# A change to a kernel

A Trainium2 kernel in raw Bass. Each change is traced through the code before it is run; then its result is given, and at the end why.

## The inputs

From the reference program:

~~~python
kernel_name = 'mk_cond_resid_d4_seqx_r4_5e9815'
~~~

The reference program's inputs, by name, type and shape:

~~~text
x: float32 [64, 64, 256]
cond_1024: float32 [64, 256]
L0_cond_Wx: float32 [256, 256]
L0_cond_Wh: float32 [256, 256]
L0_cond_b: float32 [256]
L1_cond_WQ_w: float32 [256, 1024]
L1_cond_WQ_b: float32 [1024]
L1_cond_WK_w: float32 [256, 1024]
L1_cond_WK_b: float32 [1024]
L1_cond_WV_w: float32 [256, 1024]
L1_cond_WV_b: float32 [1024]
L1_cond_WO_w: float32 [1024, 256]
L1_cond_WO_b: float32 [256]
L2_cond_Wx: float32 [256, 1024]
L2_cond_Wh: float32 [256, 1024]
L2_cond_b: float32 [1024]
L3_cond_Wx: float32 [256, 256]
L3_cond_Wh: float32 [256, 256]
L3_cond_b: float32 [256]
~~~

## The kernel

This version passes the check below.

~~~python
from contextlib import ExitStack
import concourse.bass as bass
from concourse import mybir
N, T, D = 64, 64, 256
HEADS, HEAD_DIM = 16, 64
E = HEADS * HEAD_DIM
P = 128
KT = D // P
F = E // P
PER_TILE = HEAD_DIM // F
STEPS = 4
C = STEPS * N
CHUNKS = T // STEPS
SLOTS = 8
J = 4
WIN = (STEPS + 2) * N
KRING, XRING = 4, 3
RNN0 = 1
SPLIT = 8
KEYS = 9
PAD = 17
SCORES = 18
HEADSUM = 26
SHIFT = 27
EXP = 28
NORM = 29
MIX = 30
ATTSPLIT = 31
OUTPROJ = 32
X2 = 40
LSTM = 42
HIDDEN = 43
RNN3 = 51
LAST = RNN3 + 2 * (STEPS - 1)
DEPTH = LAST // SLOTS
SM = 7
ADDS = F - 1
B_RNN0, B_LSTM, B_RNN3, B_Q, B_K, B_V, B_O, B_END = 0, 2, 10, 12, 20, 28, 36, 38
def sequence_stack_kernel(nc, x_in, cond_in, bias_in, ones_in, rnn0_in, rnn3_in, lstm_x_in, lstm_h_in,
                          wq_in, wk_in, wv_in, wo_in, out):
    f32, f32r = mybir.dt.float32, mybir.dt.float32r
    ALU, ACT = mybir.AluOpType, mybir.ActivationFunctionType
    ctx = ExitStack()
    with ctx:
        def sb(name, shape, dt=f32):
            return ctx.enter_context(nc.sbuf_tensor(name, [P, *shape], dt))
        def bank(name, banks=1):
            return ctx.enter_context(nc.psum_tensor(name, [P, banks * 512], f32))
        def sem(name):
            return ctx.enter_context(nc.semaphore(name))
        X = sb("X", [KT, T * N])
        rnn_w = [sb("rnn0_w", [2, KT, D]), sb("rnn3_w", [2, KT, D])]
        lstm_wx = sb("lstm_wx", [KT, 4 * D])
        lstm_wh = sb("lstm_wh", [KT, 4 * D])
        wq = [sb("wq_hi", [KT, F, P], f32r), sb("wq_lo", [KT, F, P], f32r)]
        wk = [sb("wk_hi", [KT, F, P], f32r), sb("wk_lo", [KT, F, P], f32r)]
        wo = [sb("wo_hi", [F, D], f32r), sb("wo_lo", [F, D], f32r)]
        bias = sb("bias", [B_END])
        half_bias = sb("half_bias", [6])
        ones = sb("head_ones", [P])
        keys = sb("keys", [KRING, F, WIN])
        relay_k = sb("relay_k", [F, N])
        relay_v = sb("relay_v", [F, N])
        x1_hi = sb("x1_hi", [XRING, KT, C], f32r)
        x1_lo = sb("x1_lo", [XRING, KT, C], f32r)
        prod = sb("prod", [2, J, C])
        score = sb("score", [J, C])
        W = sb("W", [J, C])
        pair = sb("pair", [2, C])
        single = sb("single", [C])
        alpha = sb("alpha", [J, C])
        mix = sb("mix", [J, C])
        att = sb("att", [2, C])
        att_hi = sb("att_hi", [2, C], f32r)
        att_lo = sb("att_lo", [2, C], f32r)
        h = [sb("h0", [2, KT, N]), sb("h3", [2, KT, N])]
        h2 = sb("h2", [2, KT, N])
        gates = sb("gates", [F, N])
        cell = sb("cell", [KT, N])
        room = keys[:, 2:4].rearrange("p a f w -> p (a f w)")
        stage_k = room[:, 0:KT * E].rearrange("p (k f m) -> p k f m", k=KT, f=F)
        stage_v = room[:, KT * E:2 * KT * E].rearrange("p (k f m) -> p k f m", k=KT, f=F)
        stage_q = room[:, 2 * KT * E:3 * KT * E].rearrange("p (k f m) -> p k f m", k=KT, f=F)
        stage_o = prod[:].rearrange("p a j c -> p (a j c)").rearrange("p (f m) -> p f m", f=F)
        ps_rnn = [bank("ps_rnn0"), bank("ps_rnn3")]
        ps_lstm = bank("ps_lstm")
        ps_q = bank("ps_q")
        ps_k = bank("ps_k")
        ps_s = bank("ps_s", 2)
        ps_o = bank("ps_o")
        ld_first = sem("ld_first")
        ld_x = [sem(f"ld_x{i}") for i in range(4)]
        ld_k, ld_v, ld_q, ld_o = sem("ld_k"), sem("ld_v"), sem("ld_q"), sem("ld_o")
        ld_ones, ld_lstm, ld_rnn3 = sem("ld_ones"), sem("ld_lstm"), sem("ld_rnn3")
        ld_relay = sem("ld_relay")
        X_LOADS = [(0, 1), (1, 2), (2, 6), (6, CHUNKS)]
        w_hi = sem("w_hi")
        w_lo = sem("w_lo")
        relay_mm = sem("relay_mm")
        relay_done = sem("relay_done")
        padded = sem("padded")
        half_done = sem("half_done")
        rnn_mm = [sem("rnn0_mm"), sem("rnn3_mm")]
        lstm_mm = sem("lstm_mm")
        k_mm, q_mm, o_mm = sem("k_mm"), sem("q_mm"), sem("o_mm")
        s_mm = sem("s_mm")
        rnn_h = [sem("rnn0_h"), sem("rnn3_h")]
        gates_done, tanh_c = sem("gates_done"), sem("tanh_c")
        k_done = sem("k_done")
        s_copied, exp_done = sem("s_copied"), sem("exp_done")
        x1_hi_done, att_hi_done = sem("x1_hi_done"), sem("att_hi_done")
        x1_done, x3_done, x4_done = sem("x1_done"), sem("x3_done"), sem("x4_done")
        x1_lo_done, x2_done = sem("x1_lo_done"), sem("x2_done")
        prod_done, mix_done, att_lo_done = sem("prod_done"), sem("mix_done"), sem("att_lo_done")
        softmax = sem("softmax")
        cell_chain = sem("cell_chain")
        h2_done = sem("h2_done")
        score_add = sem("score_add")
        mix_pair = sem("mix_pair")
        att_done = sem("att_done")
        stored = sem("stored")
        def wait(eng, semaphore, value):
            if not isinstance(value, int) or value > 0:
                eng.wait_ge(semaphore, value)
        def place(rnd, slot, offset):
            if (offset - slot) % SLOTS:
                return None
            chunk = rnd - (offset - slot) // SLOTS
            return chunk if not isinstance(chunk, int) or 0 <= chunk < CHUNKS else None
        def rounds(eng, one_round):
            for rnd in range(DEPTH + 1):
                one_round(rnd)
            with eng.Fori(DEPTH + 1, CHUNKS) as rnd:
                one_round(rnd)
            for rnd in range(CHUNKS, CHUNKS + DEPTH + 1):
                one_round(rnd)
        def columns(chunk, step=0, steps=STEPS):
            return bass.ds(chunk * C + step * N, steps * N)
        def window(ring, f):
            a = keys[:, ring, f, 0:C]
            return bass.AP(tensor=a.tensor, offset=a.offset, ap=[a.ap[0], [N, 3], [1, C]])
        def over_steps(a):
            return a.unsqueeze(1).broadcast_to([P, STEPS, N])
        def by_step(a):
            return a.rearrange("p (s n) -> p s n", n=N)
        block = ctx.enter_context(nc.Block())
        @block.sync
        def _(sp):
            def load_x(i):
                a, b = X_LOADS[i]
                sp.dma_start(X[:, :, a * C:b * C], x_in[:, :, a * C:b * C]).then_inc(ld_x[i], 16)
            load_x(0)
            sp.dma_start(rnn_w[0][:], rnn0_in).then_inc(ld_first, 16)
            sp.dma_start(h[0][:, 1], cond_in).then_inc(ld_first, 16)
            sp.dma_start(bias[:], bias_in).then_inc(ld_first, 16)
            load_x(1)
            sp.dma_start(h[1][:, 1], cond_in).then_inc(ld_relay, 16)
            sp.dma_start(stage_k, wk_in).then_inc(ld_k, 16)
            sp.dma_start(stage_v, wv_in).then_inc(ld_v, 16)
            sp.dma_start(stage_q, wq_in).then_inc(ld_q, 16)
            load_x(2)
            sp.dma_start(stage_o, wo_in).then_inc(ld_o, 16)
            sp.dma_start(ones[:], ones_in).then_inc(ld_ones, 16)
            load_x(3)
            sp.dma_start(h2[:, 1], cond_in).then_inc(ld_lstm, 16)
            sp.dma_start(lstm_wx[:], lstm_x_in).then_inc(ld_lstm, 16)
            sp.dma_start(lstm_wh[:], lstm_h_in).then_inc(ld_lstm, 16)
            sp.dma_start(rnn_w[1][:], rnn3_in).then_inc(ld_rnn3, 16)
            with sp.Fori(0, CHUNKS) as c:
                sp.wait_ge(x4_done, STEPS * c + STEPS)
                sp.dma_start(out[:, :, columns(c)], X[:, :, columns(c)]).then_inc(stored, 16)
            sp.wait_ge(stored, 16 * CHUNKS)
        @block.gpsimd
        def _(pool):
            def add_scores(c, f):
                if f == 0:
                    return
                wait(pool, prod_done, F * c + f + 1)
                if f == 1:
                    wait(pool, s_mm, c)
                    first = prod[:, 0]
                else:
                    wait(pool, score_add, ADDS * c + f - 1)
                    first = score[:]
                nc.gpsimd.tensor_tensor(score[:], first, prod[:, f % 2], ALU.add).then_inc(score_add, 1)
            def add_mix(c, f):
                wait(pool, mix_done, F * c + f + 1)
                nc.gpsimd.tensor_tensor(mix[:, 0:2], mix[:, 0:2], mix[:, 2:4], ALU.add).then_inc(mix_pair, 1)
                wait(pool, att_lo_done, F * c + f - 1)
                wait(pool, mix_pair, F * c + f + 1)
                nc.gpsimd.tensor_tensor(att[:, f % 2], mix[:, 0], mix[:, 1], ALU.add).then_inc(att_done, 1)
            def one_round(rnd):
                for slot in range(SLOTS):
                    for f in range(F):
                        c = place(rnd, slot, SCORES + f)
                        if c is not None:
                            add_scores(c, f)
                    for f in range(F):
                        c = place(rnd, slot, MIX + f)
                        if c is not None:
                            add_mix(c, f)
            rounds(pool, one_round)
        @block.scalar
        def _(act):
            def split_weights(stage, parts, loaded):
                act.wait_ge(loaded, 16)
                nc.scalar.activation(parts[0][:], stage, ACT.Copy).then_inc(w_hi, 1)
            def split_x1(c):
                wait(act, x1_done, STEPS * c + STEPS)
                wait(act, q_mm, F * (c - XRING + 1))
                nc.scalar.activation(x1_hi[:, c % XRING], X[:, :, columns(c)], ACT.Copy).then_inc(x1_hi_done, 1)
            def keep_keys(c, f):
                if f == 0 and isinstance(c, int) and c == 1:
                    act.wait_ge(w_lo, 2)
                    act.wait_ge(relay_mm, 1)
                wait(act, k_mm, F * c + f + 1)
                wait(act, mix_done, F * (c - KRING + 1) + f + 1)
                b = bias[:, B_K + f:B_K + f + 1]
                nxt = not isinstance(c, int) or c + 1 < CHUNKS
                prv = not isinstance(c, int) or c > 0
                if nxt:
                    nc.scalar.activation(keys[:, (c + 1) % KRING, f, 0:N], ps_k[:, C - N:C], ACT.Identity, bias=b)
                if prv:
                    nc.scalar.activation(keys[:, (c + KRING - 1) % KRING, f, WIN - N:WIN], ps_k[:, 0:N],
                                         ACT.Identity, bias=b)
                nc.scalar.activation(keys[:, c % KRING, f, N:WIN - N], ps_k[:, 0:C],
                                     ACT.Identity, bias=b).then_inc(k_done, 1)
            def rnn_step(layer, c, s):
                wait(act, rnn_mm[layer], STEPS * c + s + 1)
                wait(act, (x1_done, x4_done)[layer], STEPS * c + s - 1)
                b0 = (B_RNN0, B_RNN3)[layer]
                for m in range(KT):
                    last = nc.scalar.activation(h[layer][:, s % 2, m], ps_rnn[layer][:, m * N:(m + 1) * N],
                                                ACT.Tanh, bias=bias[:, b0 + m:b0 + m + 1])
                last.then_inc(rnn_h[layer], 1)
            def lstm_gates(c, s):
                if s == 0 and isinstance(c, int) and c == 0:
                    act.wait_ge(half_done, 1)
                wait(act, lstm_mm, STEPS * c + s + 1)
                wait(act, h2_done, STEPS * c + s)
                for m in range(F):
                    a = ps_lstm[:, m * N:(m + 1) * N]
                    if m < 6:
                        last = nc.scalar.activation(gates[:, m], a, ACT.Tanh, bias=half_bias[:, m:m + 1], scale=0.5)
                    else:
                        last = nc.scalar.activation(gates[:, m], a, ACT.Tanh,
                                                    bias=bias[:, B_LSTM + m:B_LSTM + m + 1])
                last.then_inc(gates_done, 1)
            def lstm_tanh_c(c, s):
                wait(act, cell_chain, 4 * (STEPS * c + s + 1))
                nc.scalar.activation(gates[:, 6:8], cell[:], ACT.Tanh).then_inc(tanh_c, 1)
            def copy_scores(c):
                wait(act, s_mm, c + 1)
                wait(act, softmax, SM * c)
                nc.scalar.activation(W[:].rearrange("p j c -> p (j c)"), ps_s[:], ACT.Copy).then_inc(s_copied, 1)
            def exponentials(c):
                wait(act, softmax, SM * c + 3)
                nc.scalar.activation(W[:], W[:], ACT.Exp, scale=float(HEAD_DIM) ** -0.5).then_inc(exp_done, 1)
            def split_att(c, f):
                wait(act, att_done, F * c + f + 1)
                wait(act, o_mm, F * c + f - 1)
                nc.scalar.activation(att_hi[:, f % 2], att[:, f % 2], ACT.Copy).then_inc(att_hi_done, 1)
            def one_round(rnd):
                if isinstance(rnd, int) and rnd == 1:
                    split_weights(stage_k, wk, ld_k)
                    split_weights(stage_q, wq, ld_q)
                if isinstance(rnd, int) and rnd == 2:
                    split_weights(stage_o, wo, ld_o)
                for slot in range(SLOTS):
                    c = place(rnd, slot, SPLIT)
                    if c is not None:
                        split_x1(c)
                    for s in range(STEPS):
                        c = place(rnd, slot, HIDDEN + 2 * s)
                        if c is not None:
                            lstm_tanh_c(c, s)
                    for s in range(STEPS):
                        c = place(rnd, slot, RNN0 + 2 * s)
                        if c is not None:
                            rnn_step(0, c, s)
                        c = place(rnd, slot, RNN3 + 2 * s)
                        if c is not None:
                            rnn_step(1, c, s)
                    for f in range(F):
                        c = place(rnd, slot, KEYS + f)
                        if c is not None:
                            keep_keys(c, f)
                    for s in range(STEPS):
                        c = place(rnd, slot, LSTM + 2 * s)
                        if c is not None:
                            lstm_gates(c, s)
                    c = place(rnd, slot, HEADSUM)
                    if c is not None:
                        copy_scores(c)
                    c = place(rnd, slot, EXP)
                    if c is not None:
                        exponentials(c)
                    for f in range(F):
                        c = place(rnd, slot, ATTSPLIT + f)
                        if c is not None:
                            split_att(c, f)
            rounds(act, one_round)
        @block.vector
        def _(dve):
            def split_weights(stage, parts, n):
                dve.wait_ge(w_hi, n)
                nc.vector.tensor_tensor(parts[1][:], stage, parts[0][:].bitcast(f32), ALU.subtract).then_inc(w_lo, 1)
            def relay():
                dve.wait_ge(relay_mm, 1)
                for dst, b, half in ((relay_k, B_K, 0), (relay_v, B_V, 1)):
                    last = nc.vector.tensor_tensor(
                        dst[:], ps_s[:, half * 512:(half + 1) * 512].rearrange("p (f n) -> p f n", n=N),
                        bias[:, b:b + F].unsqueeze(2).broadcast_to([P, F, N]), ALU.add)
                last.then_inc(relay_done, 1)
            def add_hidden(hidden, c, s, done):
                xs = X[:, :, columns(c, s, 1)]
                nc.vector.tensor_tensor(xs, hidden[:, s % 2], xs, ALU.add).then_inc(done, 1)
            def split_x1(c):
                wait(dve, x1_done, STEPS * c + STEPS)
                wait(dve, x1_hi_done, c + 1)
                wait(dve, q_mm, F * (c - XRING + 1))
                nc.vector.tensor_tensor(x1_lo[:, c % XRING], X[:, :, columns(c)],
                                        x1_hi[:, c % XRING].bitcast(f32), ALU.subtract).then_inc(x1_lo_done, 1)
            def products(c, f):
                if isinstance(c, int) and c == 0 and f == 0:
                    dve.wait_ge(padded, 1)
                    dve.wait_ge(relay_done, 1)
                    dve.wait_ge(w_lo, 3)
                if isinstance(c, int) and c == CHUNKS - 1 and f == 0:
                    dve.wait_ge(padded, 2)
                wait(dve, q_mm, F * c + f + 1)
                if isinstance(c, int):
                    wait(dve, k_done, F * min(c + 1, CHUNKS - 1) + f + 1)
                else:
                    wait(dve, k_done, F * (c + 1) + f + 1)
                wait(dve, score_add, ADDS * c + (f - 1 if f < 2 else max(f - 2, 1)))
                b = bias[:, B_Q + f:B_Q + f + 1]
                q = ps_q[:, 0:C]
                nc.vector.scalar_tensor_tensor(out=prod[:, f % 2, 0:3], in0=q.unsqueeze(1).broadcast_to([P, 3, C]),
                                               scalar=b, in1=window(c % KRING, f), op0=ALU.add, op1=ALU.mult)
                nc.vector.scalar_tensor_tensor(out=by_step(prod[:, f % 2, 3]), in0=by_step(q), scalar=b,
                                               in1=over_steps(relay_k[:, f]),
                                               op0=ALU.add, op1=ALU.mult).then_inc(prod_done, 1)
            def shift_scores(c):
                wait(dve, s_copied, c + 1)
                nc.vector.tensor_tensor(pair[:], W[:, 0:2], W[:, 2:4], ALU.max).then_inc(softmax, 1)
                wait(dve, softmax, SM * c + 1)
                nc.vector.tensor_tensor(single[:], pair[:, 0], pair[:, 1], ALU.max).then_inc(softmax, 1)
                wait(dve, softmax, SM * c + 2)
                nc.vector.tensor_tensor(W[:], W[:], single[:].unsqueeze(1).broadcast_to([P, J, C]),
                                        ALU.subtract).then_inc(softmax, 1)
            def normalise(c):
                wait(dve, exp_done, c + 1)
                nc.vector.tensor_tensor(pair[:], W[:, 0:2], W[:, 2:4], ALU.add).then_inc(softmax, 1)
                wait(dve, softmax, SM * c + 4)
                nc.vector.tensor_tensor(single[:], pair[:, 0], pair[:, 1], ALU.add).then_inc(softmax, 1)
                wait(dve, softmax, SM * c + 5)
                nc.vector.reciprocal(pair[:, 0], single[:]).then_inc(softmax, 1)
                wait(dve, softmax, SM * c + 6)
                wait(dve, mix_done, F * c)
                nc.vector.tensor_tensor(alpha[:], W[:], pair[:, 0:1].broadcast_to([P, J, C]),
                                        ALU.mult).then_inc(softmax, 1)
            def weigh(c, f):
                wait(dve, softmax, SM * c + SM)
                wait(dve, att_done, F * c + f)
                nc.vector.tensor_tensor(mix[:, 0:3], alpha[:, 0:3], window(c % KRING, f), ALU.mult)
                nc.vector.tensor_tensor(by_step(mix[:, 3]), by_step(alpha[:, 3]), over_steps(relay_v[:, f]),
                                        ALU.mult).then_inc(mix_done, 1)
            def split_att(c, f):
                wait(dve, att_hi_done, F * c + f + 1)
                wait(dve, o_mm, F * c + f - 1)
                nc.vector.tensor_tensor(att_lo[:, f % 2], att[:, f % 2], att_hi[:, f % 2].bitcast(f32),
                                        ALU.subtract).then_inc(att_lo_done, 1)
            def add_attention(c):
                wait(dve, o_mm, F * c + F)
                for m in range(KT):
                    xs = X[:, m, columns(c)]
                    last = nc.vector.scalar_tensor_tensor(out=xs, in0=ps_o[:, m * C:(m + 1) * C],
                                                          scalar=bias[:, B_O + m:B_O + m + 1], in1=xs,
                                                          op0=ALU.add, op1=ALU.add)
                last.then_inc(x2_done, 1)
            def lstm_cell(c, s):
                n = 4 * (STEPS * c + s)
                wait(dve, gates_done, STEPS * c + s + 1)
                nc.vector.tensor_scalar(gates[:, 0:6], gates[:, 0:6], 0.5, 0.5, ALU.mult, ALU.add).then_inc(cell_chain, 1)
                wait(dve, cell_chain, n + 1)
                nc.vector.tensor_tensor(gates[:, 0:2], gates[:, 0:2], gates[:, 6:8], ALU.mult).then_inc(cell_chain, 1)
                nc.vector.tensor_tensor(cell[:], gates[:, 2:4], cell[:], ALU.mult).then_inc(cell_chain, 1)
                wait(dve, cell_chain, n + 3)
                nc.vector.tensor_tensor(cell[:], gates[:, 0:2], cell[:], ALU.add).then_inc(cell_chain, 1)
            def lstm_hidden(c, s):
                wait(dve, tanh_c, STEPS * c + s + 1)
                wait(dve, x3_done, STEPS * c + s - 1)
                nc.vector.tensor_tensor(h2[:, s % 2], gates[:, 4:6], gates[:, 6:8], ALU.mult).then_inc(h2_done, 1)
                wait(dve, h2_done, STEPS * c + s + 1)
                add_hidden(h2, c, s, x3_done)
            nc.vector.memset(cell[:], 0.0)
            nc.vector.memset(keys[:, 0, :, 0:N], 0.0).then_inc(padded, 1)
            dve.wait_ge(padded, 1)
            def one_round(rnd):
                if isinstance(rnd, int) and rnd == 1:
                    split_weights(stage_k, wk, 1)
                    relay()
                    split_weights(stage_q, wq, 2)
                    nc.vector.tensor_scalar(half_bias[:], bias[:, B_LSTM:B_LSTM + 6], 0.5, None,
                                            ALU.mult).then_inc(half_done, 1)
                if isinstance(rnd, int) and rnd == 2:
                    split_weights(stage_o, wo, 3)
                for slot in range(SLOTS):
                    for s in range(STEPS):
                        c = place(rnd, slot, HIDDEN + 2 * s)
                        if c is not None:
                            lstm_hidden(c, s)
                    c = place(rnd, slot, SPLIT)
                    if c is not None:
                        split_x1(c)
                    c = place(rnd, slot, X2)
                    if c is not None:
                        add_attention(c)
                    c = place(rnd, slot, PAD)
                    if isinstance(c, int) and c == CHUNKS - 1:
                        wait(dve, mix_done, F * (c - KRING + 1))
                        nc.vector.memset(keys[:, c % KRING, :, WIN - N:WIN], 0.0).then_inc(padded, 1)
                    for f in range(F):
                        c = place(rnd, slot, SCORES + f)
                        if c is not None:
                            products(c, f)
                    for f in range(F):
                        c = place(rnd, slot, MIX + f)
                        if c is not None:
                            weigh(c, f)
                    c = place(rnd, slot, SHIFT)
                    if c is not None:
                        shift_scores(c)
                    c = place(rnd, slot, NORM)
                    if c is not None:
                        normalise(c)
                    for s in range(STEPS):
                        c = place(rnd, slot, LSTM + 2 * s)
                        if c is not None:
                            lstm_cell(c, s)
                    for s in range(STEPS):
                        c = place(rnd, slot, RNN0 + 2 * s)
                        if c is not None:
                            wait(dve, rnn_h[0], STEPS * c + s + 1)
                            add_hidden(h[0], c, s, x1_done)
                        c = place(rnd, slot, RNN3 + 2 * s)
                        if c is not None:
                            wait(dve, rnn_h[1], STEPS * c + s + 1)
                            add_hidden(h[1], c, s, x4_done)
                    for f in range(F):
                        c = place(rnd, slot, ATTSPLIT + f)
                        if c is not None:
                            split_att(c, f)
            rounds(dve, one_round)
        @block.tensor
        def _(pe):
            def exact_product(dst, weights, moving, start, stop):
                (w_hi_part, w_lo_part), (m_hi, m_lo) = weights, moving
                nc.tensor.matmul(dst, w_hi_part, m_hi, start=start, stop=False, skip_group_check=True)
                nc.tensor.matmul(dst, w_hi_part, m_lo, start=False, stop=False, skip_group_check=True)
                return nc.tensor.matmul(dst, w_lo_part, m_hi, start=False, stop=stop, skip_group_check=True)
            def rnn_step(layer, c, s):
                if isinstance(c, int) and layer == 0 and s == 0:
                    for i, (a, _) in enumerate(X_LOADS):
                        if a == c:
                            pe.wait_ge(ld_x[i], 16)
                if isinstance(c, int) and layer == 0 and s == 0 and c == 0:
                    pe.wait_ge(ld_first, 48)
                if layer == 1:
                    if isinstance(c, int) and c == 0 and s == 0:
                        pe.wait_ge(ld_rnn3, 16)
                    wait(pe, x3_done, STEPS * c + s + 1)
                w = rnn_w[layer]
                wait(pe, rnn_h[layer], STEPS * c + s)
                for m in range(KT):
                    dst = ps_rnn[layer][:, m * N:(m + 1) * N]
                    for k in range(KT):
                        nc.tensor.matmul(dst, w[:, 0, k, m * P:(m + 1) * P], X[:, k, columns(c, s, 1)],
                                         start=(m == 0 and k == 0), stop=False, skip_group_check=True)
                    for k in range(KT):
                        last = nc.tensor.matmul(dst, w[:, 1, k, m * P:(m + 1) * P], h[layer][:, (s + 1) % 2, k],
                                                start=False, stop=(k == KT - 1), skip_group_check=True)
                last.then_inc(rnn_mm[layer], 1)
            def lstm_step(c, s):
                if isinstance(c, int) and c == 0 and s == 0:
                    pe.wait_ge(ld_lstm, 48)
                if s == 0:
                    wait(pe, x2_done, c + 1)
                wait(pe, gates_done, STEPS * c + s)
                for m in range(F):
                    for k in range(KT):
                        nc.tensor.matmul(ps_lstm[:, m * N:(m + 1) * N], lstm_wx[:, k, m * P:(m + 1) * P],
                                         X[:, k, columns(c, s, 1)],
                                         start=(m == 0 and k == 0), stop=False, skip_group_check=True)
                wait(pe, h2_done, STEPS * c + s)
                for m in range(F):
                    for k in range(KT):
                        last = nc.tensor.matmul(ps_lstm[:, m * N:(m + 1) * N], lstm_wh[:, k, m * P:(m + 1) * P],
                                                h2[:, (s + 1) % 2, k],
                                                start=False, stop=(k == KT - 1), skip_group_check=True)
                last.then_inc(lstm_mm, 1)
            def project(dst, w, c, f):
                for k in range(KT):
                    last = exact_product(dst, (w[0][:, k, f], w[1][:, k, f]),
                                         (x1_hi[:, c % XRING, k], x1_lo[:, c % XRING, k]),
                                         start=(k == 0), stop=(k == KT - 1))
                return last
            def project_keys(c, f):
                if isinstance(c, int) and c == 0 and f == 0:
                    pe.wait_ge(w_lo, 1)
                if f == 0:
                    wait(pe, x1_lo_done, c + 1)
                wait(pe, k_done, F * c + f)
                project(ps_k[:, 0:C], wk, c, f).then_inc(k_mm, 1)
            def project_queries(c, f):
                if isinstance(c, int) and c == 0 and f == 0:
                    pe.wait_ge(w_lo, 2)
                wait(pe, prod_done, F * c + f)
                project(ps_q[:, 0:C], wq, c, f).then_inc(q_mm, 1)
            def project_out(c, f):
                if isinstance(c, int) and c == 0 and f == 0:
                    pe.wait_ge(w_lo, 3)
                if f == 0:
                    wait(pe, x2_done, c)
                wait(pe, att_lo_done, F * c + f + 1)
                for m in range(KT):
                    cols = slice(m * P, (m + 1) * P)
                    last = exact_product(ps_o[:, m * C:(m + 1) * C], (wo[0][:, f, cols], wo[1][:, f, cols]),
                                         (att_hi[:, f % 2], att_lo[:, f % 2]),
                                         start=(f == 0 and m == 0), stop=(f == F - 1))
                last.then_inc(o_mm, 1)
            def sum_heads(c):
                if isinstance(c, int) and c == 0:
                    pe.wait_ge(ld_ones, 16)
                    pe.wait_ge(relay_done, 1)
                wait(pe, score_add, ADDS * c + ADDS)
                wait(pe, s_copied, c)
                for half in range(2):
                    last = nc.tensor.matmul(ps_s[:, half * 512:(half + 1) * 512], ones[:],
                                            score[:, 2 * half:2 * half + 2], start=True, stop=True)
                last.then_inc(s_mm, 1)
            def relay():
                pe.wait_ge(ld_k, 16)
                pe.wait_ge(ld_v, 16)
                pe.wait_ge(ld_relay, 16)
                for half, stage in enumerate((stage_k, stage_v)):
                    for f in range(F):
                        for k in range(KT):
                            last = nc.tensor.matmul(ps_s[:, half * 512 + f * N:half * 512 + (f + 1) * N],
                                                    stage[:, k, f], h[1][:, 1, k],
                                                    start=(f == 0 and k == 0), stop=(k == KT - 1),
                                                    skip_group_check=True)
                last.then_inc(relay_mm, 1)
            def one_round(rnd):
                if isinstance(rnd, int) and rnd == 1:
                    relay()
                for slot in range(SLOTS):
                    for s in range(STEPS):
                        c = place(rnd, slot, LSTM + 2 * s)
                        if c is not None:
                            lstm_step(c, s)
                    for s in range(STEPS):
                        c = place(rnd, slot, RNN0 + 2 * s)
                        if c is not None:
                            rnn_step(0, c, s)
                        c = place(rnd, slot, RNN3 + 2 * s)
                        if c is not None:
                            rnn_step(1, c, s)
                    for f in range(F):
                        c = place(rnd, slot, SCORES + f)
                        if c is not None:
                            project_queries(c, f)
                    for f in range(F):
                        c = place(rnd, slot, KEYS + f)
                        if c is not None:
                            project_keys(c, f)
                    for f in range(F):
                        c = place(rnd, slot, OUTPROJ + f)
                        if c is not None:
                            project_out(c, f)
                    c = place(rnd, slot, HEADSUM)
                    if c is not None:
                        sum_heads(c)
            rounds(pe, one_round)
def kernel(x, cond_1024, L0_cond_Wx, L0_cond_Wh, L0_cond_b, L1_cond_WQ_w, L1_cond_WQ_b, L1_cond_WK_w,
           L1_cond_WK_b, L1_cond_WV_w, L1_cond_WV_b, L1_cond_WO_w, L1_cond_WO_b, L2_cond_Wx, L2_cond_Wh,
           L2_cond_b, L3_cond_Wx, L3_cond_Wh, L3_cond_b):
    import concourse.bacc as bacc
    import numpy as np
    from concourse.bass_utils import run_bass_kernel_spmd
    def rows(w):
        w = np.asarray(w)
        return w.reshape(-1, P, w.shape[1]).transpose(1, 0, 2)
    def heads_permuted(w):
        w = np.asarray(w)
        return w.reshape(-1, HEADS, F, PER_TILE).transpose(0, 2, 1, 3).reshape(-1, E)
    def projection(w):
        return rows(heads_permuted(w)).reshape(P, KT, F, P)
    def bias_columns(b):
        return np.asarray(b).reshape(-1, P).T
    def head_bias(b):
        return bias_columns(heads_permuted(np.asarray(b)[None]))
    head_of = np.arange(P) // PER_TILE
    arrays = {
        "x_in": np.asarray(x).transpose(2, 1, 0).reshape(KT, P, T * N).transpose(1, 0, 2),
        "cond_in": np.asarray(cond_1024).T.reshape(KT, P, N).transpose(1, 0, 2),
        "bias_in": np.concatenate([bias_columns(L0_cond_b), bias_columns(L2_cond_b), bias_columns(L3_cond_b),
                                   head_bias(L1_cond_WQ_b), head_bias(L1_cond_WK_b), head_bias(L1_cond_WV_b),
                                   bias_columns(L1_cond_WO_b)], axis=1),
        "ones_in": (head_of[:, None] == head_of[None, :]).astype(np.float32),
        "rnn0_in": np.stack([rows(L0_cond_Wx), rows(L0_cond_Wh)], axis=1),
        "rnn3_in": np.stack([rows(L3_cond_Wx), rows(L3_cond_Wh)], axis=1),
        "lstm_x_in": rows(L2_cond_Wx),
        "lstm_h_in": rows(L2_cond_Wh),
        "wq_in": projection(L1_cond_WQ_w),
        "wk_in": projection(L1_cond_WK_w),
        "wv_in": projection(L1_cond_WV_w),
        "wo_in": rows(heads_permuted(np.asarray(L1_cond_WO_w).T).T),
    }
    arrays = {name: np.ascontiguousarray(a) for name, a in arrays.items()}
    nc = bacc.Bacc("TRN2", target_bir_lowering=False, num_devices=1)
    args = [nc.dram_tensor(name, a.shape, mybir.dt.from_np(a.dtype), kind="ExternalInput").ap()
            for name, a in arrays.items()]
    out = nc.dram_tensor("out", (P, KT, T * N), mybir.dt.float32, kind="ExternalOutput").ap()
    sequence_stack_kernel(nc, *args, out)
    got = np.asarray(run_bass_kernel_spmd(nc, [arrays], core_ids=[0]).results[0]["out"])
    return got.transpose(1, 0, 2).reshape(D, T, N).transpose(2, 1, 0)
~~~

## The check

Each version is built for the chip and then run in the instruction-level simulator with its race detector on. The run must end, and the outputs must be finite and agree with the reference within bounds. A version can fail by a data race, a semaphore race, a deadlock, NaN or inf, wrong values, a read of memory that it has not written, or a refusal by the build. The simulator fills memory that was never written with NaN and refuses most reads of bytes that still belong to an earlier tile.

## Change 1, to the kernel above

~~~diff
--- before.py
+++ after.py
@@ -15,22 +15,25 @@
 J = 4
 WIN = (STEPS + 2) * N
 KRING, XRING = 4, 3
+RNN0_X = 0
 RNN0 = 1
 SPLIT = 8
 KEYS = 9
 PAD = 17
 SCORES = 18
-HEADSUM = 26
-SHIFT = 27
+HEADSUM = 27
+SHIFT = 28
 EXP = 28
 NORM = 29
 MIX = 30
 ATTSPLIT = 31
 OUTPROJ = 32
 X2 = 40
+LSTM_X = 41
 LSTM = 42
 HIDDEN = 43
-RNN3 = 51
+RNN3_X = 48
+RNN3 = 49
 LAST = RNN3 + 2 * (STEPS - 1)
 DEPTH = LAST // SLOTS
 SM = 7
@@ -82,8 +85,8 @@
         stage_v = room[:, KT * E:2 * KT * E].rearrange("p (k f m) -> p k f m", k=KT, f=F)
         stage_q = room[:, 2 * KT * E:3 * KT * E].rearrange("p (k f m) -> p k f m", k=KT, f=F)
         stage_o = prod[:].rearrange("p a j c -> p (a j c)").rearrange("p (f m) -> p f m", f=F)
-        ps_rnn = [bank("ps_rnn0"), bank("ps_rnn3")]
-        ps_lstm = bank("ps_lstm")
+        ps_rnn = bank("ps_rnn")
+        ps_lstm = bank("ps_lstm", 2)
         ps_q = bank("ps_q")
         ps_k = bank("ps_k")
         ps_s = bank("ps_s", 2)
@@ -100,11 +103,11 @@
         relay_done = sem("relay_done")
         padded = sem("padded")
         half_done = sem("half_done")
-        rnn_mm = [sem("rnn0_mm"), sem("rnn3_mm")]
+        rnn_mm = sem("rnn_mm")
         lstm_mm = sem("lstm_mm")
         k_mm, q_mm, o_mm = sem("k_mm"), sem("q_mm"), sem("o_mm")
         s_mm = sem("s_mm")
-        rnn_h = [sem("rnn0_h"), sem("rnn3_h")]
+        rnn_h = sem("rnn_h")
         gates_done, tanh_c = sem("gates_done"), sem("tanh_c")
         k_done = sem("k_done")
         s_copied, exp_done = sem("s_copied"), sem("exp_done")
@@ -134,6 +137,15 @@
                 one_round(rnd)
             for rnd in range(CHUNKS, CHUNKS + DEPTH + 1):
                 one_round(rnd)
+        def rnn_chunks(rnd, slot, later, offsets=(RNN0, RNN3)):
+            chunks = [(layer, place(rnd, slot, offset + later)) for layer, offset in enumerate(offsets)]
+            return [(layer, c) for layer, c in chunks if c is not None]
+        def rnn_part(layer, m, step, steps):
+            at = ((layer * KT + m) * 2 + step) * N
+            return ps_rnn[:, at:at + steps * N]
+        def lstm_part(m, step, steps):
+            at = (m * 2 + step) * N
+            return ps_lstm[:, at:at + steps * N]
         def columns(chunk, step=0, steps=STEPS):
             return bass.ds(chunk * C + step * N, steps * N)
         def window(ring, f):
@@ -225,21 +237,22 @@
                                          ACT.Identity, bias=b)
                 nc.scalar.activation(keys[:, c % KRING, f, N:WIN - N], ps_k[:, 0:C],
                                      ACT.Identity, bias=b).then_inc(k_done, 1)
-            def rnn_step(layer, c, s):
-                wait(act, rnn_mm[layer], STEPS * c + s + 1)
-                wait(act, (x1_done, x4_done)[layer], STEPS * c + s - 1)
-                b0 = (B_RNN0, B_RNN3)[layer]
-                for m in range(KT):
-                    last = nc.scalar.activation(h[layer][:, s % 2, m], ps_rnn[layer][:, m * N:(m + 1) * N],
-                                                ACT.Tanh, bias=bias[:, b0 + m:b0 + m + 1])
-                last.then_inc(rnn_h[layer], 1)
+            def rnn_step(rnd, s, chunks):
+                wait(act, rnn_mm, STEPS * rnd + s + 1)
+                for layer, c in chunks:
+                    wait(act, (x1_done, x4_done)[layer], STEPS * c + s - 1)
+                    b0 = (B_RNN0, B_RNN3)[layer]
+                    for m in range(KT):
+                        last = nc.scalar.activation(h[layer][:, s % 2, m], rnn_part(layer, m, s % 2, 1),
+                                                    ACT.Tanh, bias=bias[:, b0 + m:b0 + m + 1])
+                last.then_inc(rnn_h, 1)
             def lstm_gates(c, s):
                 if s == 0 and isinstance(c, int) and c == 0:
                     act.wait_ge(half_done, 1)
                 wait(act, lstm_mm, STEPS * c + s + 1)
                 wait(act, h2_done, STEPS * c + s)
                 for m in range(F):
-                    a = ps_lstm[:, m * N:(m + 1) * N]
+                    a = lstm_part(m, s % 2, 1)
                     if m < 6:
                         last = nc.scalar.activation(gates[:, m], a, ACT.Tanh, bias=half_bias[:, m:m + 1], scale=0.5)
                     else:
@@ -275,12 +288,9 @@
                         if c is not None:
                             lstm_tanh_c(c, s)
                     for s in range(STEPS):
-                        c = place(rnd, slot, RNN0 + 2 * s)
-                        if c is not None:
-                            rnn_step(0, c, s)
-                        c = place(rnd, slot, RNN3 + 2 * s)
-                        if c is not None:
-                            rnn_step(1, c, s)
+                        chunks = rnn_chunks(rnd, slot, 2 * s)
+                        if chunks:
+                            rnn_step(rnd, s, chunks)
                     for f in range(F):
                         c = place(rnd, slot, KEYS + f)
                         if c is not None:
@@ -426,6 +436,10 @@
                         if c is not None:
                             products(c, f)
                     for f in range(F):
+                        c = place(rnd, slot, ATTSPLIT + f)
+                        if c is not None:
+                            split_att(c, f)
+                    for f in range(F):
                         c = place(rnd, slot, MIX + f)
                         if c is not None:
                             weigh(c, f)
@@ -442,16 +456,12 @@
                     for s in range(STEPS):
                         c = place(rnd, slot, RNN0 + 2 * s)
                         if c is not None:
-                            wait(dve, rnn_h[0], STEPS * c + s + 1)
+                            wait(dve, rnn_h, STEPS * rnd + s + 1)
                             add_hidden(h[0], c, s, x1_done)
                         c = place(rnd, slot, RNN3 + 2 * s)
                         if c is not None:
-                            wait(dve, rnn_h[1], STEPS * c + s + 1)
+                            wait(dve, rnn_h, STEPS * rnd + s + 1)
                             add_hidden(h[1], c, s, x4_done)
-                    for f in range(F):
-                        c = place(rnd, slot, ATTSPLIT + f)
-                        if c is not None:
-                            split_att(c, f)
             rounds(dve, one_round)
         @block.tensor
         def _(pe):
@@ -460,29 +470,37 @@
                 nc.tensor.matmul(dst, w_hi_part, m_hi, start=start, stop=False, skip_group_check=True)
                 nc.tensor.matmul(dst, w_hi_part, m_lo, start=False, stop=False, skip_group_check=True)
                 return nc.tensor.matmul(dst, w_lo_part, m_hi, start=False, stop=stop, skip_group_check=True)
-            def rnn_step(layer, c, s):
-                if isinstance(c, int) and layer == 0 and s == 0:
-                    for i, (a, _) in enumerate(X_LOADS):
-                        if a == c:
-                            pe.wait_ge(ld_x[i], 16)
-                if isinstance(c, int) and layer == 0 and s == 0 and c == 0:
-                    pe.wait_ge(ld_first, 48)
-                if layer == 1:
-                    if isinstance(c, int) and c == 0 and s == 0:
-                        pe.wait_ge(ld_rnn3, 16)
-                    wait(pe, x3_done, STEPS * c + s + 1)
-                w = rnn_w[layer]
-                wait(pe, rnn_h[layer], STEPS * c + s)
-                for m in range(KT):
-                    dst = ps_rnn[layer][:, m * N:(m + 1) * N]
-                    for k in range(KT):
-                        nc.tensor.matmul(dst, w[:, 0, k, m * P:(m + 1) * P], X[:, k, columns(c, s, 1)],
-                                         start=(m == 0 and k == 0), stop=False, skip_group_check=True)
-                    for k in range(KT):
-                        last = nc.tensor.matmul(dst, w[:, 1, k, m * P:(m + 1) * P], h[layer][:, (s + 1) % 2, k],
-                                                start=False, stop=(k == KT - 1), skip_group_check=True)
-                last.then_inc(rnn_mm[layer], 1)
-            def lstm_step(c, s):
+            def rnn_inputs(rnd, s, chunks):
+                wait(pe, rnn_h, STEPS * rnd + s)
+                first = True
+                for layer, c in chunks:
+                    if isinstance(c, int) and layer == 0 and s == 0:
+                        for i, (a, _) in enumerate(X_LOADS):
+                            if a == c:
+                                pe.wait_ge(ld_x[i], 16)
+                        if c == 0:
+                            pe.wait_ge(ld_first, 48)
+                    if layer == 1:
+                        if isinstance(c, int) and c == 0 and s == 0:
+                            pe.wait_ge(ld_rnn3, 16)
+                        wait(pe, x3_done, STEPS * c + s + 2)
+                    for m in range(KT):
+                        for k in range(KT):
+                            nc.tensor.matmul(rnn_part(layer, m, 0, 2), rnn_w[layer][:, 0, k, m * P:(m + 1) * P],
+                                             X[:, k, columns(c, s, 2)],
+                                             start=first, stop=False, skip_group_check=True)
+                            first = False
+            def rnn_step(rnd, s, chunks):
+                wait(pe, rnn_h, STEPS * rnd + s)
+                for layer, _ in chunks:
+                    for m in range(KT):
+                        for k in range(KT):
+                            last = nc.tensor.matmul(rnn_part(layer, m, s % 2, 1),
+                                                    rnn_w[layer][:, 1, k, m * P:(m + 1) * P],
+                                                    h[layer][:, (s + 1) % 2, k],
+                                                    start=False, stop=(k == KT - 1), skip_group_check=True)
+                last.then_inc(rnn_mm, 1)
+            def lstm_inputs(c, s):
                 if isinstance(c, int) and c == 0 and s == 0:
                     pe.wait_ge(ld_lstm, 48)
                 if s == 0:
@@ -490,13 +508,14 @@
                 wait(pe, gates_done, STEPS * c + s)
                 for m in range(F):
                     for k in range(KT):
-                        nc.tensor.matmul(ps_lstm[:, m * N:(m + 1) * N], lstm_wx[:, k, m * P:(m + 1) * P],
-                                         X[:, k, columns(c, s, 1)],
-                                         start=(m == 0 and k == 0), stop=False, skip_group_check=True)
+                        nc.tensor.matmul(lstm_part(m, 0, 2), lstm_wx[:, k, m * P:(m + 1) * P],
+                                         X[:, k, columns(c, s, 2)],
+                                         start=(m % (F // 2) == 0 and k == 0), stop=False, skip_group_check=True)
+            def lstm_step(c, s):
                 wait(pe, h2_done, STEPS * c + s)
                 for m in range(F):
                     for k in range(KT):
-                        last = nc.tensor.matmul(ps_lstm[:, m * N:(m + 1) * N], lstm_wh[:, k, m * P:(m + 1) * P],
+                        last = nc.tensor.matmul(lstm_part(m, s % 2, 1), lstm_wh[:, k, m * P:(m + 1) * P],
                                                 h2[:, (s + 1) % 2, k],
                                                 start=False, stop=(k == KT - 1), skip_group_check=True)
                 last.then_inc(lstm_mm, 1)
@@ -561,12 +580,9 @@
                         if c is not None:
                             lstm_step(c, s)
                     for s in range(STEPS):
-                        c = place(rnd, slot, RNN0 + 2 * s)
-                        if c is not None:
-                            rnn_step(0, c, s)
-                        c = place(rnd, slot, RNN3 + 2 * s)
-                        if c is not None:
-                            rnn_step(1, c, s)
+                        chunks = rnn_chunks(rnd, slot, 2 * s)
+                        if chunks:
+                            rnn_step(rnd, s, chunks)
                     for f in range(F):
                         c = place(rnd, slot, SCORES + f)
                         if c is not None:
@@ -575,13 +591,20 @@
                         c = place(rnd, slot, KEYS + f)
                         if c is not None:
                             project_keys(c, f)
+                    c = place(rnd, slot, HEADSUM)
+                    if c is not None:
+                        sum_heads(c)
+                    for half in range(2):
+                        chunks = rnn_chunks(rnd, slot, half * SLOTS // 2, (RNN0_X, RNN3_X))
+                        if chunks:
+                            rnn_inputs(rnd, 2 * half, chunks)
+                        c = place(rnd, slot, LSTM_X + half * SLOTS // 2)
+                        if c is not None:
+                            lstm_inputs(c, 2 * half)
                     for f in range(F):
                         c = place(rnd, slot, OUTPROJ + f)
                         if c is not None:
                             project_out(c, f)
-                    c = place(rnd, slot, HEADSUM)
-                    if c is not None:
-                        sum_heads(c)
             rounds(pe, one_round)
 def kernel(x, cond_1024, L0_cond_Wx, L0_cond_Wh, L0_cond_b, L1_cond_WQ_w, L1_cond_WQ_b, L1_cond_WK_w,
            L1_cond_WK_b, L1_cond_WV_w, L1_cond_WV_b, L1_cond_WO_w, L1_cond_WO_b, L2_cond_Wx, L2_cond_Wh,
~~~

### Trace

1. Hunks, in order.
- Constants: `HEADSUM` 26→27, `SHIFT` 27→28, `RNN3` 51→49. New are `RNN0_X` 0, `LSTM_X` 41 and `RNN3_X` 48. `LAST` becomes 55 and `DEPTH` 6.
- PSUM: one `ps_rnn` bank for both layers; `ps_lstm` takes two banks.
- Semaphores: `rnn_mm` and `rnn_h` become single.
- Helpers `rnn_chunks`, `rnn_part`, `lstm_part`.
- ScalarE: `rnn_step` handles both layers with one increment; `lstm_gates` reads `lstm_part`.
- VectorE: `split_att` moves from the end of a slot to between `products` and `weigh`; hidden adds wait on the shared `rnn_h`.
- TensorE: input matmuls are split off as `rnn_inputs` and `lstm_inputs` (two steps wide). `sum_heads` moves ahead of `project_out`.

2. PSUM budget. Banks are 1 + 2 + 1 + 1 + 2 + 1 = 8, and the Trainium skill gives 8 per partition. The highest `rnn_part` start is (3·2+1)·64 = 448, ending at 512. The highest `lstm_part(m, 0, 2)` is 896..1024. Each 128-column output stays in one bank, since 128 divides 512. The space fits.

3. Loop ranges. `DEPTH + 1` = 7, so rounds 0..6 are Python integers, 7..15 are the `Fori`, and 16..22 are integers. Do the integer-only waits still occur? X loads begin at chunks 0, 1, 2, 6, and RNN0 meets chunk 6 in round 6, an integer. RNN3 chunk 0 is also round 6; LSTM chunk 0 is round 5. The pad of chunk 15 falls in round 17. In the `Fori`, RNN3 has c = 1..9, in range. All special waits survive the shorter prologue.

4. Shared RNN counts. Layer 0 runs in rounds 0..15 and layer 1 in rounds 6..21, so each round 0..21 gives exactly four increments. `wait(act, rnn_mm, STEPS * rnd + s + 1)` in round 6, s = 2 is 27, and 24 + 3 increments exist. Round 22 has no chunks and issues none. Both layers' offsets are equal modulo 8 (1 and 49, 0 and 48), so the lists match between `rnn_inputs` and `rnn_step`.

5. Does the single `start=first` clear partial sums still needed? `rnn_inputs` for s = 0 runs at slot 0 after `wait(pe, rnn_h, STEPS * rnd + s)`, when ScalarE has read all earlier results. It clears the bank's bits, later inputs overwrite clear columns and then accumulate, and the steps at slots 1 and 3 add. The s = 2 pair runs at slot 4 after `rnn_h` has reached 4·rnd + 2, so step 1 has been read. For bank access, each `rnn_step` waits for the preceding ScalarE read. The bits and the bank use are ordered.

6. LSTM inputs. `start=(m % (F // 2) == 0 and k == 0)` is true at m = 0 and 4, once in each bank. `wait(pe, gates_done, STEPS * c + s)` orders the earlier gate reads. Within a pair, `wait(pe, h2_done, STEPS * c + s)` puts step 1 after step 0's gates, since h2 needs `tanh_c`, which needs the cell, which needs the gates. X columns s and s+1 hold x2 because `x2_done` is awaited at s = 0 and x3 for s+1 is written only after its own `lstm_mm`. That chain holds.

7. Layer 1 inputs: `wait(pe, x3_done, STEPS * c + s + 2)`. In round 6, slot 4, s = 2, the value is 4, from hidden s = 3 at offset 49, which is round 6, slot 1. Its `lstm_step` is at offset 48, first in TensorE's slot 0. No TensorE instruction needed by that chain sits behind the wait.

8. `HEADSUM` at 27, slot 3. `score_add` for f = 7 is at offset 25, so `wait(pe, score_add, ADDS * c + ADDS)` is fed earlier. GPSIMD's f = 1 add for the next chunk is at offset 19, also slot 3, and waits for `s_mm`. TensorE's `project_queries` f = 1 needs `prod_done` only for f = 0. `sum_heads` then runs and releases the add.

9. `SHIFT` and `EXP` are now both 28, slot 4, while `split_att` moved on VectorE. ScalarE's order within a slot is `copy_scores`, `exponentials`, `split_att`. VectorE's is `products`, `split_att`, `weigh`, `shift_scores`. Can the two queues block each other in slot 4? `ATTSPLIT + f` = 36 for f = 5, which also lands in slot 4.

10. Round 4, slot 4. `place(4, 4, 36)` gives 4 − 32/8 = 0, so both engines have `split_att(0, 5)`. `place(4, 4, 28)` gives 4 − 24/8 = 1, so ScalarE has `exponentials(1)` and VectorE `shift_scores(1)`.
- ScalarE reaches `wait(act, softmax, SM * c + 3)` with value 10 first.
- VectorE reaches `wait(dve, att_hi_done, F * c + f + 1)` with value 6 first.

11. Can either value come from elsewhere? `softmax` is incremented three times by `shift_scores` and four by `normalise`, all on VectorE. Chunk 0 leaves 7; 8, 9, 10 come from `shift_scores(1)`, which lies behind `split_att(0, 5)` on VectorE's queue. `att_hi_done` is incremented only by ScalarE's `split_att`. f = 0 ran in round 3, slot 7, and f = 1..4 in round 4, slots 0..3, giving 5. The sixth is ScalarE's `split_att(0, 5)`, behind `exponentials(1)`. The Trainium skill's PSUM page says ScalarE and VectorE queues are strict FIFO, so neither instruction overtakes its blocked predecessor. The cycle is closed.

12. Could the earlier code have met this? There `SHIFT` was 27, a slot before `EXP`, and VectorE's `split_att` stood at the end of the slot. Both margins are gone.

13. Does something fail before round 4, slot 4? Rounds 0..3 use RNN0 with the waits of step 4, keys and queries with unchanged waits, and softmax of chunk 0. In round 3, slot 4, `exponentials(0)` waits for 3, and `place(3, 4, 36)` is −1, so VectorE has no `split_att` there and `shift_scores(0)` runs. The round 4 splits at slots 0..3 meet no exponential on ScalarE: `att_done` comes from GPSIMD after `weigh` of f, one offset earlier. The moved `split_att` keeps its `o_mm` and `att_hi_done` waits, so its data order is unchanged. No earlier race was found.

14. Ranking. The cycle in step 10 does not depend on timing: it arises on every schedule in round 4, before any LSTM or RNN3 work. The forecast is that ScalarE and VectorE stop against each other, the remaining engines starve, and the run does not end.

Verdict before the run: it deadlocks (chance of passing: 3 in 100).

### Result

The version deadlocked.

~~~text
DeadlockException: Deadlock detected!
simulate(): machine quiescent with 42 timeline(s) still parked — deadlock:
  core 0 I-167: parked on SemWait { wait: SyncWait { sync_type: semaphore, id: 139, ant_name: Some("mix_done"), wait_mode: sem_ge_imm, wait_value: Some(7), wait_reg: None }, receive_overhead_ns: 35 }
  core 0 I-2321: parked on SemWait { wait: SyncWait { sync_type: semaphore, id: 132, ant_name: Some("att_hi_done"), wait_mode: sem_ge_imm, wait_value: Some(6), wait_reg: None }, receive_overhead_ns: 11 }
  core 0 I-4512: parked on SemWait { wait: SyncWait { sync_type: semaphore, id: 140, ant_name: Some("att_lo_done"), wait_mode: sem_ge_imm, wait_value: Some(6), wait_reg: None }, receive_overhead_ns: 29 }
~~~

## Trying a fix

Step 10 found this fault. Parked I-2321 is VectorE's `att_hi_done` wait for 6. The waits on `mix_done` 7 and `att_lo_done` 6 are GPSIMD's `add_mix(0, 6)` and TensorE's `project_out(0, 5)`, starved. ScalarE must issue `split_att` before `exponentials`; VectorE's moved split and both offsets then stay.

~~~diff
--- before.py
+++ after.py
@@ -303,11 +303,11 @@
                     if c is not None:
                         copy_scores(c)
+                    for f in range(F):
+                        c = place(rnd, slot, ATTSPLIT + f)
+                        if c is not None:
+                            split_att(c, f)
                     c = place(rnd, slot, EXP)
                     if c is not None:
                         exponentials(c)
-                    for f in range(F):
-                        c = place(rnd, slot, ATTSPLIT + f)
-                        if c is not None:
-                            split_att(c, f)
             rounds(act, one_round)
         @block.vector
~~~

ScalarE's `split_att(0, 5)` needs `att_done` 6, fed by `weigh(0, 5)` and `add_mix(0, 5)` in slot 3, and nothing from `exponentials(1)`. VectorE then passes its split, runs `shift_scores(1)` and releases the exponential; `normalise` follows in slot 5. No count, buffer or PSUM use changes. The risk is a fault in the first LSTM or RNN3 rounds, which the deadlock hid; the traced waits there hold. Chance of passing: 88 in 100.

The patched version passed the check.

The run confirms that moving ScalarE's `split_att` loop ahead of `exponentials` cures the deadlock and that no second fault stood behind it in the simulator; the patched version was not run on a chip. The whole change is kept. What it gives up is that `exponentials(c)` now waits behind the split of slot 4. Another place would be VectorE, with `shift_scores` issued before `split_att`; that was not run.

## Why change 1 failed

The deciding rule is the code's issue order plus the strict FIFO that the Trainium skill gives for ScalarE and VectorE: a producer behind its own engine's blocked wait cannot release the other engine. Before the change, `SHIFT` at 27 put the shift a slot ahead of its exponential, and VectorE's split stood last in the slot. By that rule a chip would hang too; not run.

The trace in hindsight. The forecast was right. Steps 9 to 11 decided it: both offsets fall in slot 4, and each producer stands behind the other engine's wait. The printed `att_hi_done` wait at 6 matches step 10. ScalarE's `softmax` wait for 10 is not among the three printed lines of the 42 parked timelines; it follows from the code, and the patch, which changes only ScalarE's order, bears it out. Step 12 names the old protection. The failing run stopped before the LSTM and RNN3 rounds, so steps 6 and 7 gain support only from the patched version, which keeps that code and passed.

To carry over. When stage offsets are made equal or a stage moves within a slot, list each engine's issue order around that slot with chunk numbers. Then check that no cycle of in-order engines exists in which each waits for something that the next one issues only after its own blocked wait.
